# A change to a kernel

A Trainium2 kernel in raw Bass. Each change is traced through the code before it is run; then its result is given, and at the end why.

## The kernel

This version passes the check below. Parts that the changes do not touch are left out, as marked.

~~~python
import concourse.bass as bass
from concourse import mybir
from contextlib import ExitStack
F32 = mybir.dt.float32
BF16 = mybir.dt.bfloat16
ALU = mybir.AluOpType
ACT = mybir.ActivationFunctionType
AX = mybir.AxisListType
P = 128
C = 256
CK = C // P
CH = 512
TT = CH // P
HEADS, KVH, HD = 16, 4, 16
REP = HEADS // KVH
KW = KVH * HD
NE = 8
DI, DS, DTR = 512, 16, 16
DM = DI // P
TAPS = 4
HALO = TAPS - 1
WIN = CH + 2 * HALO
UNITS = DM * DS
class Phase:
# ... lines 25 to 28 left out
    def sb(self, name, shape, dtype=F32):
        return self.ctx.enter_context(self.nc.sbuf_tensor(f"{self.tag}_{name}", shape, dtype))
    def sem(self, name):
        self.sems.append(self.nc.alloc_semaphore(f"{self.tag}_{name}"))
        return self.sems[-1]
    def __exit__(self, *exc):
        if exc[0] is None:
# ... lines 36 to 39 left out
def looped(eng, n, body):
    if n > 1:
        with eng.Fori(0, n - 1) as i:
            body(i, False)
    body(n - 1, True)
def hold(eng, sem, value, passed):
    eng.wait_ge(sem, value)
    eng.sem_inc(passed, 1)
def rows(ap, i):
    return ap[bass.ds(i * CH, CH), :].rearrange("(t p) c -> p t c", p=P)
def cols(ap, i):
    return ap[:, bass.ds(i * CH, CH)].rearrange("(m p) t -> p m t", p=P)
def make_constants(nc, ident):
    with Phase(nc, "const") as ph:
        made = ph.sem("made")
        with nc.Block() as block:
            @block.gpsimd
            def _(pool):
                nc.gpsimd.memset(ident[:, :], 0.0).then_inc(made, 1)
                pool.wait_ge(made, 1)
                nc.gpsimd.affine_select(out=ident[:, :], in_=ident[:, :], compare_op=ALU.not_equal, fill=1.0,
                                        base=0, pattern=[[-1, P]], channel_multiplier=1).then_inc(made, 1)
                pool.wait_ge(made, 2)
def ffn_in(nc, tag, psum, ident, x, t_out, qp, kp, v_out, w_norm, wqT, wkT, wvT, B, S):
    NC = S // CH
    n_chunks = B * NC
    STORES = 16 * (TT + 3 * (CK + 1))
    with Phase(nc, tag) as ph:
        sb, sem = ph.sb, ph.sem
# ... lines 69 to 88 left out
        dve_passed, sp_passed = sem("dve_passed"), sem("sp_passed")
# ... lines 90 to 92 left out
        stored = sem("stored")
        with nc.Block() as block:
            @block.sync
            def _(sp):
# ... lines 97 to 101 left out
                def chunk(i, last):
                    if not last:
# ... lines 104 to 108 left out
                    b, token = i // NC, bass.ds((i % NC) * CH, CH)
                    for t in range(TT):
                        sp.dma_start(v_out[bass.ds(b * KVH, KVH), bass.ds((i % NC) * CH + t * P, P), :]
                                     .rearrange("g p d -> p g d"),
                                     vs[:, t, :].rearrange("p (g d) -> p g d", g=KVH)).then_inc(stored, 16)
                    for part, done in enumerate((high, mid, low)):
                        sp.wait_ge(done, 2 * (i + 1))
                        for m in range(CK):
                            heads = bass.ds(b * HEADS + m * (P // HD), P // HD)
                            sp.dma_start(qp[heads, part, :, token], q3[:, part, m, :]).then_inc(stored, 16)
                        sp.dma_start(kp[bass.ds(b * KVH, KVH), part, :, token], k3[:, part, :]).then_inc(stored, 16)
                looped(sp, n_chunks, chunk)
                sp.wait_ge(t_stored, 16 * n_chunks)
                sp.wait_ge(stored, STORES * n_chunks)
            @block.vector
            def _(dve):
                def norm(i):
# ... lines 126 to 128 left out
                    hold(dve, stats, 2 * TT * i + TT, dve_passed)
# ... lines 130 to 151 left out
                def split(i):
                    dve.wait_ge(q_ps, i + 1)
                    dve.wait_ge(high, 2 * i + 1)
                    nc.vector.tensor_tensor(qr[:, :, :], psum[:, 2:4, :], q3[:, 0, :, :], ALU.subtract).then_inc(rest, 1)
                    dve.wait_ge(high, 2 * i + 2)
                    nc.vector.tensor_tensor(kr[:, :], psum[0:KW, 4, :], k3[:, 0, :], ALU.subtract).then_inc(rest, 1)
                    dve.wait_ge(stored, STORES * i)
                    dve.wait_ge(mid, 2 * i + 1)
                    nc.vector.tensor_tensor(q3[:, 2, :, :], qr[:, :, :], q3[:, 1, :, :], ALU.subtract).then_inc(low, 1)
                    dve.wait_ge(mid, 2 * i + 2)
                    nc.vector.tensor_tensor(k3[:, 2, :], kr[:, :], k3[:, 1, :], ALU.subtract).then_inc(low, 1)
                norm(0)
                def chunk(i, last):
                    if not last:
                        norm(i + 1)
                    split(i)
                looped(dve, n_chunks, chunk)
            @block.tensor
            def _(pe):
                pe.wait_ge(w_in, 64)
                def chunk(i, last):
                    pe.wait_ge(aT_sb, CK * i)
                    for t in range(TT):
                        pe.wait_ge(a_ready, TT * i + t + 1)
                        for k in range(CK):
                            ins = nc.tensor.transpose(psum[:, k, t * P:(t + 1) * P], an[:, t, k * P:(k + 1) * P],
                                                      ident[:, :])
                    ins.then_inc(aT_ps, 1)
# ... lines 180 to 182 left out
                    for m in range(CK):
                        for k in range(CK):
                            ins = nc.tensor.matmul(psum[:, 2 + m, :], wq[:, k, m * P:(m + 1) * P], aT[:, k, :],
                                                   start=k == 0, stop=k == CK - 1)
                    ins.then_inc(q_ps, 1)
                    for k in range(CK):
                        ins = nc.tensor.matmul(psum[0:KW, 4, :], wk[:, k, :], aT[:, k, :],
                                               start=k == 0, stop=k == CK - 1)
                    ins.then_inc(k_ps, 1)
                    for t in range(TT):
                        for k in range(CK):
                            ins = nc.tensor.matmul(psum[:, 5, t * KW:(t + 1) * KW], aT[:, k, t * P:(t + 1) * P],
                                                   wv[:, k, :], start=k == 0, stop=k == CK - 1)
                    ins.then_inc(v_ps, 1)
                looped(pe, n_chunks, chunk)
            @block.scalar
            def _(act):
# ... lines 200 to 204 left out
                def chunk(i, last):
# ... lines 206 to 209 left out
                    if not last:
                        root(i + 1)
                    act.wait_ge(q_ps, i + 1)
                    act.wait_ge(stored, STORES * i)
                    nc.scalar.activation(q3[:, 0, :, :], psum[:, 2:4, :], ACT.Copy).then_inc(high, 1)
                    act.wait_ge(k_ps, i + 1)
                    nc.scalar.activation(k3[:, 0, :], psum[0:KW, 4, :], ACT.Copy).then_inc(high, 1)
                    act.wait_ge(v_ps, i + 1)
                    nc.scalar.activation(vs[:, :, :], psum[:, 5, 0:TT * KW].rearrange("p (t n) -> p t n", n=KW),
                                         ACT.Copy).then_inc(v_ready, 1)
                    act.wait_ge(rest, 2 * i + 1)
                    nc.scalar.activation(q3[:, 1, :, :], qr[:, :, :], ACT.Copy).then_inc(mid, 1)
                    act.wait_ge(rest, 2 * i + 2)
                    nc.scalar.activation(k3[:, 1, :], kr[:, :], ACT.Copy).then_inc(mid, 1)
                root(0)
                looped(act, n_chunks, chunk)
PARTS = 6 * HD
SROWS = PARTS + 3
VW = 32
NEG = -3.0e38
def attention(nc, tag, psum, ident, qp, kp, v_in, ao, B, S):
    NT_Q = S // P
# ... lines 232 to 296 stand in the diff
                        src = qp[bass.ds(it * REP, REP), 0:n, :, :]
                        sp.dma_start(q[row:row + n * HD, :, :], src.rearrange("h p d t -> (p d) h t")).then_inc(loaded[par], 16)
                        for r in range(n):
                            sp.dma_start(k[row + r * HD:row + (r + 1) * HD, :],
                                         kp[bass.ds(it, 1), 3 - n, :, :].rearrange("o d t -> (o d) t")).then_inc(loaded[par], 16)
                        row += n * HD
                    sp.dma_start(v[:, :, 0:HD], v_in[bass.ds(it, 1), :, :].rearrange("o (n p) d -> p (o n) d", p=P)
                                 ).then_inc(loaded[par], 16)
                def put_maxima(it, par):
# ... lines 306 to 335 stand in the diff
                            hold(pool, e_ready, E0 + 2 * (it * NB + s + 1), pool_passed)
                            part = E[:, s % PB, :, off:off + P]
                            nc.gpsimd.affine_select(out=part, in_=part, compare_op=ALU.is_ge, fill=0.0, base=0,
                                                    pattern=[[0, REP], [1, P]], channel_multiplier=-1).then_inc(masked, 1)
                phase_steps(pool, step)
# ... lines 341 to 413 stand in the diff
                        off = max(diag(s), 0) * P
                        def score(h):
                            if h % 2 == 0:
                                pe.wait_ge(e_ready, E0 + 2 * (it * NB + s) + h // 2 - 1)
                            ins = nc.tensor.matmul(psum[:, h, off:CH], k[:, kb * P:(kb + 1) * P],
# ... lines 419 to 447 stand in the diff
                    act.wait_ge(mT_ps, it + 1)
                    act.wait_ge(m_in, 48 * it)
                    nc.scalar.activation(m3[:, 0, :], psum[0:MROWS, turn_bank(("max", 0)), 0:P], ACT.Copy).then_inc(m_high, 1)
                def split_middle(it):
                    act.wait_ge(m_rest, it + 1)
                    nc.scalar.activation(m3[:, 1, :], mr[:, :], ACT.Copy).then_inc(m_mid, 1)
# ... lines 454 to 460 stand in the diff
                            act.wait_ge(s_ps, 2 * (it * NB + s) + hp + 1)
                            if hp == 0:
# ... lines 463 to 503 stand in the diff
                    dve.wait_ge(m_mid, it + 1)
                    nc.vector.tensor_tensor(m3[:, 2, :], mr[:, :], m3[:, 1, :], ALU.subtract).then_inc(m_low, 1)
                def normalise(it, qb):
                    dve.wait_ge(oT_ps, it * NQB + qb + 1)
                    o = psum[:, turn_bank(("out", qb)), :].rearrange("p (t h d) -> p t h d", t=TT, h=REP)
                    dve.wait_ge(normed, it * NQB + qb)
                    nc.vector.reciprocal(rec[:, :, :], o[:, :, :, HD]).then_inc(recip, 1)
                    dve.wait_ge(recip, it * NQB + qb + 2)
                    dve.wait_ge(stored, 16 * (it * NQB + qb))
                    nc.vector.tensor_tensor(on[:, :, :, :], o[:, :, :, 0:HD],
                                            rec[:, :, :].unsqueeze(3).to_broadcast([P, TT, REP, HD]), ALU.mult
                                            ).then_inc(normed, 1)
                dve.wait_ge(recip, 1)
                for s in range(NB):
# ... lines 518 to 535 stand in the diff
    ADDED0 = 6
    with Phase(nc, tag) as ph:
        sb, sem = ph.sb, ph.sem
        aos = sb("aos", [P, TT, C])
        ts = sb("ts", [P, TT, C])
        xs = [sb(f"xs{p}", [P, TT, C]) for p in range(2)]
        h = [sb(f"h{p}", [P, TT, C]) for p in range(2)]
        un = sb("un", [P, TT, C])
        aT = sb("aT", [P, CK, CH])
        uT = [sb(f"uT{p}", [P, CK, CH]) for p in range(2)]
        acc = sb("acc", [P, 2, C])
        res = sb("res", [P, TT, C])
        sq = sb("sq", [P, C])
        ss, va, ri, rs = (sb(n, [P, TT]) for n in ("ss", "va", "ri", "rs"))
        lg, ex, sel = (sb(n, [P, TT, NE]) for n in ("lg", "ex", "sel"))
        comb = [sb(f"comb{p}", [P, TT, NE]) for p in range(2)]
        gt, ge, gl, gu, above = (sb(n, [P, TT, NE, NE]) for n in ("gt", "ge", "gl", "gu", "above"))
# ... lines 553 to 560 left out
        w_in, ones, masks, sp_passed = sem("w_in"), sem("ones"), sem("masks"), sem("sp_passed")
# ... lines 562 to 566 left out
        e_ps, added, r_ready, stored = sem("e_ps"), sem("added"), sem("r_ready"), sem("stored")
        BANK_A, BANK_O, BANK_L, BANKS_E = 0, 2, 2, (4, 5, 6, 7)
        def phase_steps(eng, step):
            if n_chunks > 2:
                with eng.Fori(0, n_chunks // 2 - 1) as j:
# ... lines 572 to 575 left out
        with nc.Block() as block:
            @block.sync
            def _(sp):
                def load(i, par, first=False):
                    if not first:
                        hold(sp, aT_ps, i, sp_passed)
                        hold(sp, h_ready, 2 * i, sp_passed)
                    sp.dma_start(aos[:, :, :], rows(ao, i)).then_inc(at_in, 16)
                    sp.dma_start(ts[:, :, :], rows(t_in, i)).then_inc(at_in, 16)
                    if not first:
                        sp.wait_ge(r_ready, TT * (i - 1))
                    sp.dma_start(xs[par][:, :, :], rows(x, i)).then_inc(x_in[par], 16)
                load(0, 0, True)
# ... lines 589 to 593 left out
                def step(i, par, nxt):
                    if nxt:
                        load(i + 1, 1 - par)
                    sp.wait_ge(r_ready, TT * (i + 1))
                    sp.dma_start(rows(x_out, i), res[:, :, :]).then_inc(stored, 16)
                phase_steps(sp, step)
                sp.wait_ge(stored, 16 * n_chunks)
            @block.gpsimd
            def _(pool):
# ... lines 603 to 608 left out
            def _(pe):
                pe.wait_ge(w_in, 80)
                def project(i):
                    pe.wait_ge(at_in, 32 * (i + 1))
                    pe.wait_ge(uT_sb, CK * i)
                    for t in range(TT):
                        for k in range(CK):
                            ins = nc.tensor.transpose(psum[:, BANK_A + k, t * P:(t + 1) * P],
                                                      aos[:, t, k * P:(k + 1) * P], ident[:, :])
                    ins.then_inc(aT_ps, 1)
                    pe.wait_ge(aT_sb, CK * (i + 1))
                    pe.wait_ge(l_sb, i)
                    for t in range(TT):
                        o = psum[:, BANK_O + t // 2, (t % 2) * C:(t % 2 + 1) * C]
                        for k in range(CK):
                            ins = nc.tensor.matmul(o, aT[:, k, t * P:(t + 1) * P], wo[:, k, :],
                                                   start=k == 0, stop=k == CK - 1)
                        if t % 2:
                            ins.then_inc(o_ps, 1)
                def gate(i, par):
                    for t in range(TT):
                        pe.wait_ge(u_ready, TT * i + t + 1)
                        for k in range(CK):
                            ins = nc.tensor.transpose(psum[:, BANK_A + k, t * P:(t + 1) * P],
                                                      un[:, t, k * P:(k + 1) * P], ident[:, :])
                    ins.then_inc(uT_ps, 1)
                    pe.wait_ge(uT_sb, CK * (i + 1))
                    for t in range(TT):
                        for k in range(CK):
                            ins = nc.tensor.matmul(psum[:, BANK_L, t * NE:(t + 1) * NE], uT[par][:, k, t * P:(t + 1) * P],
                                                   wg[:, k, :], start=k == 0, stop=k == CK - 1)
                    ins.then_inc(l_ps, 1)
                def experts(i, par, tiles):
                    for t in tiles:
                        for e in range(NP):
                            n = t * NP + e
                            pe.wait_ge(added, ADDED0 + TT * NE * i + 2 * (n - 3))
                            for k in range(CK):
                                ins = nc.tensor.matmul(psum[:, BANKS_E[n % 4], :], uT[par][:, k, t * P:(t + 1) * P],
                                                       we[:, k, 2 * e:2 * e + 2, :], start=k == 0, stop=k == CK - 1)
                            ins.then_inc(e_ps, 1)
                project(0)
                gate(0, 0)
                def step(i, par, nxt):
                    if nxt:
                        project(i + 1)
                    experts(i, par, range(0, TT - 1))
                    if nxt:
                        gate(i + 1, 1 - par)
                    experts(i, par, range(TT - 1, TT))
                phase_steps(pe, step)
            @block.scalar
            def _(act):
                act.wait_ge(w_in, 80)
                def first(i, par):
# ... lines 664 to 677 left out
                    if not (isinstance(i, int) and i < 2):
                        act.wait_ge(e_ps, TT * NP * (i - 1))
# ... lines 680 to 684 left out
                first(0, 0)
                def step(i, par, nxt):
                    if nxt:
                        first(i + 1, 1 - par)
                phase_steps(act, step)
            @block.vector
            def _(dve):
# ... lines 692 to 694 left out
                def normalise(i, par):
                    for n in range(2):
                        dve.wait_ge(o_ps, 2 * i + n + 1)
                        dve.wait_ge(at_in, 32 * (i + 1))
                        nc.vector.tensor_tensor(h[par][:, 2 * n:2 * n + 2, :],
                                                psum[:, BANK_O + n, :].rearrange("p (t c) -> p t c", t=2),
# ... lines 701 to 709 left out
                def choose(i, par):
                    done = [0]
                    def did(ins):
                        ins.then_inc(gated, 1)
# ... lines 714 to 721 left out
                    did(nc.vector.reduce_max(best[:, :], lg[:, :, :], AX.X))
# ... lines 723 to 729 left out
                    did(nc.vector.reduce_sum(rank[:, :, :], above[:, :, :, :], AX.X))
# ... lines 731 to 733 left out
                    did(nc.vector.reduce_sum(den[:, :], lg[:, :, :], AX.X))
                    did(nc.vector.reciprocal(rden[:, :], den[:, :]))
                    if not (isinstance(i, int) and i < 2):
# ... lines 737 to 739 left out
                    assert done[0] == GATE
                def add_experts(i, par, tiles):
                    dve.wait_ge(comb_ready, i + 1)
                    for t in tiles:
                        for e in range(NE):
                            n = t * NE + e
                            if e % 2 == 0:
                                dve.wait_ge(e_ps, TT * NP * i + n // 2 + 1)
# ... lines 748 to 752 left out
                        if t == 0:
                            dve.wait_ge(x_in[par], 16 * (i // 2 + 1))
                            dve.wait_ge(stored, 16 * i)
# ... lines 756 to 758 left out
                normalise(0, 0)
                choose(0, 0)
                def step(i, par, nxt):
                    add_experts(i, par, range(0, 1))
                    if nxt:
                        normalise(i + 1, 1 - par)
                    add_experts(i, par, range(1, TT))
                    if nxt:
                        choose(i + 1, 1 - par)
                phase_steps(dve, step)
def mamba_in(nc, tag, psum, ident, x, base, xp, zs, w_norm, b_norm, inT, B, S):
    NC = S // CH
    n_chunks = B * NC
    with Phase(nc, tag) as ph:
        sb, sem = ph.sb, ph.sem
# ... lines 774 to 787 left out
        dve_passed, sp_passed = sem("dve_passed"), sem("sp_passed")
        s_ready, a_ready, b_ready, b_stored = sem("s_ready"), sem("a_ready"), sem("b_ready"), sem("b_stored")
        aT_ps, aT_sb, x_ps, z_ps = sem("aT_ps"), sem("aT_sb"), sem("x_ps"), sem("z_ps")
        x_ready, z_ready, stored, zeroed = sem("x_ready"), sem("z_ready"), sem("stored"), sem("zeroed")
        with nc.Block() as block:
            @block.sync
            def _(sp):
# ... lines 795 to 799 left out
                for b in range(B):
                    for at in (0, HALO + S):
                        sp.dma_start(xp[:, b, at:at + HALO].rearrange("(m p) t -> p m t", p=P), zero[:, :, :]).then_inc(zeroed, 16)
                def chunk(i, last):
# ... lines 804 to 809 left out
                    sp.dma_start(xp[:, bass.ds(i // NC, 1), bass.ds((i % NC) * CH + HALO, CH)]
                                 .rearrange("(m p) o t -> p m (o t)", p=P), xo[:, :, :]).then_inc(stored, 16)
                    hold(sp, z_ready, DM * (i + 1), sp_passed)
                    sp.dma_start(cols(zs, i), zo[:, :, :]).then_inc(stored, 16)
                looped(sp, n_chunks, chunk)
                sp.wait_ge(b_stored, 16 * n_chunks)
                sp.wait_ge(stored, 32 * n_chunks)
                sp.wait_ge(zeroed, 1 + 32 * B)
            @block.vector
            def _(dve):
# ... lines 820 to 858 left out
            def _(pe):
                pe.wait_ge(w_in, 48)
                def chunk(i, last):
                    pe.wait_ge(aT_sb, CK * i)
                    for t in range(TT):
                        pe.wait_ge(a_ready, TT * i + t + 1)
                        for k in range(CK):
                            ins = nc.tensor.transpose(psum[:, k, t * P:(t + 1) * P], an[:, t, k * P:(k + 1) * P],
# ... lines 867 to 869 left out
                    for m in range(DM):
                        for half, bank, read, made in ((0, 2, x_ready, x_ps), (1, 4, z_ready, z_ps)):
                            if not (isinstance(i, int) and i == 0 and m < 2):
                                pe.wait_ge(read, DM * i + m - 1)
                            at = half * DI + m * P
                            for k in range(CK):
                                ins = nc.tensor.matmul(psum[:, bank + m % 2, :], wi[:, k, at:at + P], aT[:, k, :],
# ... lines 877 to 885 left out
            def _(act):
# ... lines 887 to 905 left out
def mamba_scan(nc, tag, psum, ident, reverse, xp, zs, y_other, y_out, conv_w, conv_b, xprojT, dtT, dt_b, a_log, d_w, B, S):
    NC = S // CH
    N = B * NC
    BC = 2 * DS
# ... lines 910 to 912 left out
    BANK_A = 4
    bank = lambda n: 6 + n % 2
# ... lines 915 to 921 left out
    with Phase(nc, tag) as ph:
        sb, sem = ph.sb, ph.sem
# ... lines 924 to 946 left out
        sp_passed, dve_passed = sem("sp_passed"), sem("dve_passed")
        w_in, made, a_exp, a_neg = sem("w_in"), sem("made"), sem("a_exp"), sem("a_neg")
# ... lines 949 to 953 left out
        zeroed, y_read, stored = sem("zeroed"), sem("y_read"), sem("stored")
# ... lines 955 to 958 left out
        def in_steps(eng, step, start=None):
# ... lines 960 to 968 left out
                def load(i):
                    at = place(i)
                    sp.dma_start(win[:, :, :], xp[:, bass.ds(at // NC, 1), bass.ds((at % NC) * CH, WIN)]
                                 .rearrange("(m p) o t -> p m (o t)", p=P)).then_inc(win_in, 16)
                def store(i):
                    hold(sp, y_ready, DM * (i + 1), sp_passed)
                    sp.dma_start(cols(y_out, place(i)), yo[:, :, :]).then_inc(stored, 16)
# ... lines 976 to 981 left out
                def step(i, par, pending, put_off):
                    hold(sp, taps, DM * HALO * (i + 1), sp_passed)
                    load(i + 1)
                    if pending:
                        store(i - 1)
                    if reverse:
                        hold(sp, y_ready, DM * i, sp_passed)
                        sp.dma_start(zi[:, :, :], cols(zs, place(i))).then_inc(z_in, 16)
                        hold(sp, y_added, DM * (i + 1), sp_passed)
                        sp.dma_start(yi[:, :, :], cols(y_other, place(i + 1))).then_inc(y_in, 16)
                    if not put_off:
                        store(i)
# ... lines 994 to 1011 left out
                def step(i, par, pending, put_off):
                    for k, (n, m) in enumerate(UNIT):
                        pool.wait_ge(scanned, UNITS * i + k + 1)
                        if m == 0:
                            pool.wait_ge(c_sb, DS * i + n + 1)
                        pool.wait_ge(summed, SUM0 + UNITS * i + k - GB + 1)
                        nc.gpsimd.tensor_tensor(hc[:, k % GB, :], h[:, k % HB, :], cs[:, n % CB, :], ALU.mult).then_inc(hc_ready, 1)
                        if K_DU <= k < K_DU + 2 * DM and (k - K_DU) % 2 == 0:
                            times_u(i + 1, 1 - par, (k - K_DU) // 2)
# ... lines 1021 to 1113 left out
                    def split(at):
                        act.wait_ge(xp_ps, i + 1)
                        act.wait_ge(bc_rest, i)
                        nc.scalar.activation(xd[:, :], psum[0:BC + DTR, at, :], ACT.Copy).then_inc(xd_sb, 1)
                        act.wait_ge(xd_sb, i + 1)
                        nc.scalar.activation(bc[par][0:BC, :], xd[0:BC, :], ACT.Copy).then_inc(bc_high, 1)
# ... lines 1120 to 1205 left out
                    def split():
                        dve.wait_ge(bc_high, i + 1)
                        nc.vector.tensor_tensor(rest[:, :], xd[0:BC, :], bc[par][0:BC, :], ALU.subtract).then_inc(bc_rest, 1)
                        dve.wait_ge(bc_rest, i + 1)
                        nc.vector.tensor_copy(mid0[:, :], rest[:, :]).then_inc(made, 1)
# ... lines 1211 to 1277 left out
        sb, sem = ph.sb, ph.sem
# ... lines 1279 to 1282 left out
        w_in, loaded = sem("w_in"), [sem("loaded_even"), sem("loaded_odd")]
        o_ps, added, stored = sem("o_ps"), sem("added"), sem("stored")
# ... lines 1285 to 1291 left out
                def load(i, par, at):
                    sp.dma_start(ys[par][:, :, :], cols(y_in, at)).then_inc(loaded[par], 16)
                    sp.dma_start(bs[par][:, :, :], rows(base, at)).then_inc(loaded[par], 16)
# ... lines 1295 to 1297 left out
                def step(i, par):
                    sp.wait_ge(added, 2 * (i + 1))
                    sp.dma_start(rows(x_out, i), res[:, :, :]).then_inc(stored, 16)
                    load(i + 2, par, (i + 2) % n_chunks)
# ... lines 1302 to 1308 left out
                def step(i, par):
                    pe.wait_ge(loaded[par], 32 * (i // 2 + 1))
                    pe.wait_ge(added, 2 * i)
                    for t in range(TT):
                        for m in range(DM):
                            ins = nc.tensor.matmul(psum[:, 2 * par + t // 2, (t % 2) * C:(t % 2 + 1) * C],
                                                   ys[par][:, m, t * P:(t + 1) * P], wo[:, m, :], start=m == 0, stop=m == DM - 1)
                        if t % 2:
                            ins.then_inc(o_ps, 1)
# ... lines 1318 to 1320 left out
                def step(i, par):
                    dve.wait_ge(stored, 16 * i)
                    dve.wait_ge(loaded[par], 32 * (i // 2 + 1))
                    for n in range(2):
                        dve.wait_ge(o_ps, 2 * i + n + 1)
                        nc.vector.tensor_tensor(res[:, 2 * n:2 * n + 2, :],
                                                psum[:, 2 * par + n, :].rearrange("p (t c) -> p t c", t=2),
                                                bs[par][:, 2 * n:2 * n + 2, :], ALU.add).then_inc(added, 1)
                phase_steps(dve, step)
def macaron_block(nc, x, out, f, m, B, S):
    NT, N = B * S, B * S // CH
    scratch = lambda name, shape, dtype=F32: nc.dram_tensor(name, shape, dtype, kind="Internal").ap()
# ... lines 1333 to 1336 left out
    ao = scratch("ao", (NT, C))
# ... lines 1338 to 1342 left out
        psum = ctx.enter_context(nc.psum_tensor("psum", [P, 8, CH], F32))
# ... lines 1344 to 1356 left out
def kernel(**inputs):
# ... lines 1358 to 1361 left out
    B, S, _ = a["L0_attn_x"].shape
# ... lines 1363 to 1388 left out
~~~

## The check

Each version is built for the chip and then run in the instruction-level simulator with its race detector on. The run must end, and the outputs must be finite and agree with the reference within bounds. A version can fail by a data race, a semaphore race, a deadlock, NaN or inf, wrong values, a read of memory that it has not written, or a refusal by the build. The simulator fills memory that was never written with NaN and refuses most reads of bytes that still belong to an earlier tile. The race detector takes semaphore waits and drains, with what follows from them, as order. Queue order serves between TensorE's matmuls and transposes, except in the row-tile case below; on another engine it does not order a compute instruction's write after an earlier compute instruction's read, whatever the distance. It also counts as data races, when nothing orders them, two engines on one PSUM bank and 32-partition quadrant, reads included; two matmuls from different row tiles of one tiling mode into one bank and quadrant; and two Pool instructions in which different Q7 cores both read or both write the same 16 partitions, the cores being counted from each operand's start partition. A wait on an engine's compute instruction covers its earlier compute instructions. Most reads of SBUF or PSUM bytes last written under another tensor's name are refused, padding included.

## Change 1, to the kernel above

~~~diff
--- before.py
+++ after.py
@@ -232,65 +232,97 @@
     NQB = S // CH
     N = B * KVH
     MROWS = REP * NT_Q
+    NBUF = 3
+    assert N > 1 and (N - 1) % NBUF == 0
     blocks = [(qb, kb) for qb in range(NQB) for kb in range(TT * (qb + 1))]
-    pieces = [(i, h, c) for i in range(NT_Q) for h in range(REP) for c in range(0, i + 1, TT)]
-    NB, NP = len(blocks), len(pieces)
-    M_START, M_END = NB // 8, NB - max(2, NB // 10)
-    M_TURN = M_END + 1
-    before = [NP * (min(max(s, M_START), M_END) - M_START) // (M_END - M_START) for s in range(NB + 1)]
-    share = [pieces[before[s]:before[s + 1]] for s in range(NB)]
+    NB = len(blocks)
+    pieces = []
+    for i in range(NT_Q):
+        for c in range(0, i + 1, TT):
+            w = min(TT, i + 1 - c) * P
+            per = CH // w
+            pieces += [(i, c, w, range(h, h + per)) for h in range(0, REP, per)]
+    NP = len(pieces)
     PB = 4
     LAG = 2
     E0, PV0 = 1, PB - 1
+    def diag(s):
+        qb, kb = blocks[s]
+        return kb - TT * qb
     def closes(s):
         return s >= 0 and blocks[s][1] == TT * (blocks[s][0] + 1) - 1
+    M_END = NB - 5 if NB >= 10 else 1
+    M_TURN = M_END
+    M_MID = M_TURN + 1
+    span = [CH - max(diag(s), 0) * P + 64 for s in range(NB)]
+    cost = [w * len(heads) + 90 for _, _, w, heads in pieces]
+    before = [0]
+    for s in range(NB):
+        due = sum(cost) * sum(span[:s + 1]) / sum(span[:M_END])
+        n = before[-1]
+        while n < NP and sum(cost[:n + 1]) <= due + 1:
+            n += 1
+        before.append(n)
+    assert before[M_END] == NP
+    share = [pieces[before[s]:before[s + 1]] for s in range(NB)]
     uses = []
     for s in range(NB):
         uses += [("piece", n) for n in range(before[s], before[s + 1])]
-        uses += [("out", blocks[s - LAG - 1][0])] * closes(s - LAG - 1) + [("max", 0)] * (s == M_TURN)
-    uses += [("out", NQB - 1)]
+        back = s - LAG - 1
+        if back >= 0 and closes(back):
+            uses += [("out", blocks[back][0])]
+        elif back < 0 and closes(NB + back):
+            uses += [("out", NQB - 1)]
+        uses += [("max", 0)] * (s == M_TURN)
+    uses += [("gap", 0)] * (-len(uses) % 3)
     place = {use: n for n, use in enumerate(uses)}
     turn_bank = lambda use: 5 + place[use] % 3
-    last_use = lambda use: uses[place[use] - 3] if place[use] >= 3 else None
-    def last_piece(n):
-        return max((j for j in range(n) if turn_bank(("piece", j)) == turn_bank(("piece", n))), default=-1)
-    def diag(s):
-        qb, kb = blocks[s]
-        return kb - TT * qb
+    def out_of(it, qb):
+        return it - 1 if qb == NQB - 1 else it
+    def used_before(it, use):
+        n = place[use] - 3
+        for _ in range(len(uses)):
+            at, kind = (it, uses[n]) if n >= 0 else (it - 1, uses[n + len(uses)])
+            early = isinstance(it, int) and ((kind[0] == "out" and out_of(at, kind[1]) < 0) or at < -1 or (at == -1 and kind[0] == "out"))
+            if kind[0] != "gap" and not early:
+                return at, kind
+            n -= 3
+            if n < -len(uses):
+                return None
+        return None
     with Phase(nc, tag) as ph:
         sb, sem = ph.sb, ph.sem
-        Q = [sb(f"q{p}", [SROWS, REP, S], BF16) for p in range(2)]
-        K = [sb(f"k{p}", [SROWS, S], BF16) for p in range(2)]
-        V = [sb(f"v{p}", [P, S // P, VW]) for p in range(2)]
+        Q = [sb(f"q{p}", [SROWS, REP, S], BF16) for p in range(NBUF)]
+        K = [sb(f"k{p}", [SROWS, S], BF16) for p in range(NBUF)]
+        V = [sb(f"v{p}", [P, S // P, VW]) for p in range(NBUF)]
         E = sb("e", [P, PB, REP, CH])
         O = sb("o", [P, CH])
         on = sb("on", [P, TT, REP, HD])
         rec = sb("rec", [P, TT, REP])
         mask = sb("mask", [P, P], BF16)
         identb = sb("identb", [P, P], BF16)
-        mx = sb("mx", [P, MROWS, NQB])
+        mx = sb("mx", [P, REP, NT_Q, NQB])
         nm = sb("nm", [P, MROWS])
         m3 = sb("m3", [MROWS, 3, P], BF16)
         mr = sb("mr", [MROWS, P])
-        made, loaded = sem("made"), [sem("loaded_even"), sem("loaded_odd")]
+        made, loaded = sem("made"), [sem(f"loaded{p}") for p in range(NBUF)]
         m_ps, m_red, n_max, mT_ps = sem("m_ps"), sem("m_red"), sem("n_max"), sem("mT_ps")
         m_high, m_rest, m_mid, m_low, m_in = sem("m_high"), sem("m_rest"), sem("m_mid"), sem("m_low"), sem("m_in")
         sp_passed, pool_passed, pe_passed = sem("sp_passed"), sem("pool_passed"), sem("pe_passed")
         s_ps, e_ready, masked, pv = sem("s_ps"), sem("e_ready"), sem("masked"), sem("pv")
         o_sb, oT_ps, recip, normed, stored = sem("o_sb"), sem("oT_ps"), sem("recip"), sem("normed"), sem("stored")
         BANK_O = 4
+        LOADS = 160
+        N_MADE = 3 * NBUF + 2
         def phase_steps(eng, step):
-            if N > 2:
-                with eng.Fori(0, N // 2 - 1) as j:
-                    step(j * 2, 0, True, True)
-                    step(j * 2 + 1, 1, True, True)
-            step(N - 2, 0, True, False)
-            step(N - 1, 1, False, False)
+            step(0, 0, True)
+            with eng.Fori(0, (N - 1) // NBUF) as j:
+                for r in range(1, NBUF + 1):
+                    step(j * NBUF + r, r % NBUF, False)
         with nc.Block() as block:
             @block.sync
             def _(sp):
                 def load(it, par):
-                    b, g = it // KVH, it % KVH
                     q, k, v = Q[par], K[par], V[par]
                     row = 0
                     for n in (3, 2, 1):
@@ -306,30 +338,36 @@
                     for p_ in range(3):
                         sp.wait_ge((m_high, m_mid, m_low)[p_], it + 1)
                         sp.dma_start(Q[par][PARTS + p_:PARTS + p_ + 1, :, :], m3[:, p_, :]).then_inc(m_in, 16)
-                sp.wait_ge(made, 9)
-                load(0, 0)
-                load(1, 1)
+                def store(it, qb):
+                    b, g = it // KVH, it % KVH
+                    sp.wait_ge(normed, it * NQB + qb + 1)
+                    sp.dma_start(ao[bass.ds(b * S + qb * CH, CH), bass.ds(g * REP * HD, REP * HD)]
+                                 .rearrange("(t p) c -> p t c", p=P),
+                                 on[:, :, :, :].rearrange("p t h d -> p t (h d)")).then_inc(stored, 16)
+                sp.wait_ge(made, N_MADE + 1)
+                for it in range(NBUF - 1):
+                    load(it, it)
                 put_maxima(0, 0)
-                def step(it, par, nxt, ld):
-                    b, g = it // KVH, it % KVH
-                    for qb in range(NQB):
-                        if nxt and qb == NQB - 1:
-                            put_maxima(it + 1, 1 - par)
-                        sp.wait_ge(normed, it * NQB + qb + 1)
-                        sp.dma_start(ao[bass.ds(b * S + qb * CH, CH), bass.ds(g * REP * HD, REP * HD)]
-                                     .rearrange("(t p) c -> p t c", p=P),
-                                     on[:, :, :, :].rearrange("p t h d -> p t (h d)")).then_inc(stored, 16)
-                    if ld:
-                        hold(sp, pv, PV0 + (it + 1) * NB, sp_passed)
-                        load(it + 2, par)
+                def step(it, par, first):
+                    if not first:
+                        store(it - 1, NQB - 1)
+                        hold(sp, pv, PV0 + it * NB, sp_passed)
+                    load((it + 2) % N, (par + 2) % NBUF)
+                    for qb in range(NQB - 1):
+                        store(it, qb)
+                    put_maxima(it + 1, (par + 1) % NBUF)
                 phase_steps(sp, step)
+                store(N - 1, NQB - 1)
                 sp.wait_ge(stored, 16 * NQB * N)
+                sp.wait_ge(m_in, 48 * (N + 1))
+                for p in range(NBUF):
+                    sp.wait_ge(loaded[p], LOADS * len(range(p, N + 2, NBUF)))
             @block.gpsimd
             def _(pool):
-                pool.wait_ge(made, 8)
+                pool.wait_ge(made, N_MADE)
                 nc.gpsimd.affine_select(out=mask[:, :], in_=mask[:, :], compare_op=ALU.is_ge, fill=NEG, base=0,
                                         pattern=[[-1, P]], channel_multiplier=1).then_inc(made, 1)
-                def step(it, par, nxt, ld):
+                def step(it, par, first):
                     for s in range(NB):
                         if diag(s) >= 0:
                             off = diag(s) * P
@@ -341,73 +379,71 @@
             @block.tensor
             def _(pe):
                 pe.sem_inc(pv, PV0)
-                pe.wait_ge(made, 9)
+                pe.wait_ge(made, N_MADE + 1)
                 def bank_is_free(it, use):
-                    kind, n = last_use(use) or ("none", 0)
+                    found = used_before(it, use)
+                    if found is None:
+                        return
+                    at, (kind, n) = found
                     if kind == "piece":
-                        pe.wait_ge(m_red, (it + 1) * NP + n + 1)
+                        pe.wait_ge(m_red, (at + 1) * NP + n + 1)
                     elif kind == "out":
-                        pe.wait_ge(normed, it * NQB + n + 1)
+                        pe.wait_ge(normed, out_of(at, n) * NQB + n + 1)
                     elif kind == "max":
-                        pe.wait_ge(m_high, it + 2)
-                        pe.wait_ge(m_rest, it + 2)
-                    elif kind == "none":
-                        pe.wait_ge(m_red, (it + 1) * NP)
-                        pe.wait_ge(m_rest, it + 1)
-                        pe.wait_ge(normed, it * NQB)
+                        pe.wait_ge(m_high, at + 2)
+                        pe.wait_ge(m_rest, at + 2)
                 def maxima(it, par, first, todo, beside=True):
                     q, k = Q[par], K[par]
                     if first == 0 and todo:
-                        pe.wait_ge(loaded[par], 160 * (it // 2 + 1))
-                    for n, (i, h, c) in enumerate(todo, first):
-                        if not beside:
-                            if last_piece(n) >= 0:
-                                pe.wait_ge(m_red, last_piece(n) + 1)
+                        pe.wait_ge(loaded[par], LOADS * (it // NBUF + 1))
+                    for n, (i, c, w, heads) in enumerate(todo, first):
+                        turn = turn_bank(("piece", n))
+                        if beside:
+                            bank_is_free(it - 1, ("piece", n))
                         else:
-                            bank_is_free(it - 1, ("piece", n))
-                        w = min(TT, i + 1 - c) * P
-                        bank = psum[:, turn_bank(("piece", n)), :]
-                        is_diag = c + TT > i
-                        ins = nc.tensor.matmul(bank[:, 0:w], q[0:PARTS, h, i * P:(i + 1) * P], k[0:PARTS, c * P:c * P + w],
-                                               start=True, stop=not is_diag)
-                        if is_diag:
-                            ins = nc.tensor.matmul(bank[:, w - P:w], identb[:, :], mask[:, :], start=False, stop=True)
+                            same = [j for j in range(n) if turn_bank(("piece", j)) == turn]
+                            if same:
+                                pe.wait_ge(m_red, same[-1] + 1)
+                        for j, h in enumerate(heads):
+                            at = psum[:, turn, j * w:(j + 1) * w]
+                            is_diag = c + TT > i
+                            ins = nc.tensor.matmul(at, q[0:PARTS, h, i * P:(i + 1) * P], k[0:PARTS, c * P:c * P + w],
+                                                   start=True, stop=not is_diag)
+                            if is_diag:
+                                ins = nc.tensor.matmul(psum[:, turn, (j + 1) * w - P:(j + 1) * w], identb[:, :], mask[:, :],
+                                                       start=False, stop=True)
                         ins.then_inc(m_ps, 1)
                 def turn_maxima(it):
                     hold(pe, n_max, it + 1, pe_passed)
                     nc.tensor.transpose(psum[0:MROWS, turn_bank(("max", 0)), 0:P], nm[:, :], ident[:, :]).then_inc(mT_ps, 1)
-                def weighted(it, par, s, half):
+                def weighted(it, par, s):
                     qb, kb = blocks[s]
                     off = max(diag(s), 0) * P
-                    lo, hi = max(off, half * CH // 2), (half + 1) * CH // 2
-                    if half == 0:
-                        pe.wait_ge(e_ready, E0 + 2 * (it * NB + s + 1))
-                        if diag(s) >= 0:
-                            n_diag = sum(diag(z) >= 0 for z in range(s + 1))
-                            pe.wait_ge(masked, it * NQB * TT + n_diag)
-                        if kb == 0:
-                            pe.wait_ge(o_sb, it * NQB + qb)
-                    if lo < hi:
-                        for h in range(REP):
-                            ins = nc.tensor.matmul(psum[32 * h:32 * h + VW, BANK_O, lo:hi], V[par][:, kb, :],
-                                                   E[:, s % PB, h, lo:hi], start=kb == 0 and half == 0, stop=closes(s) and half == 1,
-                                                   tile_position=(0, 32 * h))
-                        if half:
-                            ins.then_inc(pv, 1)
-                def turn_output(it, qb, nxt):
+                    pe.wait_ge(e_ready, E0 + 2 * (it * NB + s + 1))
+                    if diag(s) >= 0:
+                        n_diag = sum(diag(z) >= 0 for z in range(s + 1))
+                        pe.wait_ge(masked, it * NQB * TT + n_diag)
+                    if kb == 0:
+                        pe.wait_ge(o_sb, it * NQB + qb)
+                    for h in range(REP):
+                        ins = nc.tensor.matmul(psum[32 * h:32 * h + VW, BANK_O, off:CH], V[par][:, kb, :],
+                                               E[:, s % PB, h, off:CH], start=kb == 0, stop=closes(s),
+                                               tile_position=(0, 32 * h))
+                    ins.then_inc(pv, 1)
+                def turn_output(it, qb, at):
                     pe.wait_ge(o_sb, it * NQB + qb + 1)
-                    if nxt:
-                        bank_is_free(it, ("out", qb))
-                    else:
-                        pe.wait_ge(normed, it * NQB + qb)
+                    if at is not None:
+                        bank_is_free(at, ("out", qb))
                     for t in range(TT):
                         ins = nc.tensor.transpose(psum[:, turn_bank(("out", qb)), t * P:(t + 1) * P], O[:, t * P:(t + 1) * P], ident[:, :])
                     ins.then_inc(oT_ps, 1)
                 for s in range(NB):
                     maxima(0, 0, before[s], share[s], beside=False)
                 turn_maxima(0)
-                def step(it, par, nxt, ld):
+                def step(it, par, first):
                     q, k = Q[par], K[par]
+                    nxt = (par + 1) % NBUF
+                    last = (par + 2) % NBUF
                     pe.wait_ge(m_in, 48 * (it + 1))
                     for s in range(NB):
                         qb, kb = blocks[s]
@@ -419,29 +455,36 @@
                                                    q[:, h, qb * CH + off:(qb + 1) * CH], start=True, stop=True)
                             if h % 2:
                                 ins.then_inc(s_ps, 1)
-                        made_m, n_m, span = 0, len(share[s]) if nxt else 0, 2 * REP
-                        def maxima_up_to(at):
-                            upto = min(n_m, -(-at * n_m // span))
-                            maxima(it + 1, 1 - par, before[s] + made_m, share[s][made_m:upto])
-                            return max(upto, made_m)
-                        for h in range(REP):
-                            made_m = maxima_up_to(h + 1 if h == 0 else h)
-                            score(h)
-                        for half in range(2):
-                            made_m = maxima_up_to(REP + 2 * half)
-                            if s >= LAG:
-                                weighted(it, par, s - LAG, half)
-                        made_m = maxima_up_to(span)
-                        if closes(s - LAG - 1):
-                            turn_output(it, blocks[s - LAG - 1][0], nxt)
-                        if nxt and s == M_TURN:
+                        cut = [before[s] + len(share[s]) * n // 4 for n in range(5)]
+                        def some_maxima(n):
+                            maxima(it + 1, nxt, cut[n], pieces[cut[n]:cut[n + 1]])
+                        score(0)
+                        score(1)
+                        some_maxima(0)
+                        score(2)
+                        score(3)
+                        some_maxima(1)
+                        some_maxima(2)
+                        if s >= LAG:
+                            weighted(it, par, s - LAG)
+                        elif not first:
+                            weighted(it - 1, last, NB + s - LAG)
+                        some_maxima(3)
+                        back = s - LAG - 1
+                        if back >= 0 and closes(back):
+                            turn_output(it, blocks[back][0], it)
+                        elif back < 0 and closes(NB + back) and not first:
+                            turn_output(it - 1, NQB - 1, it)
+                        if s == M_TURN:
                             bank_is_free(it, ("max", 0))
                             turn_maxima(it + 1)
-                    for s in range(NB - LAG, NB):
-                        weighted(it, par, s, 0)
-                        weighted(it, par, s, 1)
-                    turn_output(it, NQB - 1, nxt)
                 phase_steps(pe, step)
+                for s in range(NB - LAG, NB):
+                    weighted(N - 1, (N - 1) % NBUF, s)
+                pe.wait_ge(m_red, (N + 1) * NP)
+                pe.wait_ge(m_rest, N + 1)
+                pe.wait_ge(normed, N * NQB - 1)
+                turn_output(N - 1, NQB - 1, None)
             @block.scalar
             def _(act):
                 def split_high(it):
@@ -454,7 +497,7 @@
                 act.sem_inc(e_ready, E0)
                 split_high(0)
                 split_middle(0)
-                def step(it, par, nxt, ld):
+                def step(it, par, first):
                     for s in range(NB):
                         off = max(diag(s), 0) * P
                         for hp in range(2):
@@ -463,41 +506,45 @@
                                 act.wait_ge(pv, PV0 + it * NB + s - PB + 1)
                             nc.scalar.activation(E[:, s % PB, 2 * hp:2 * hp + 2, off:CH], psum[:, 2 * hp:2 * hp + 2, off:CH],
                                                  ACT.Exp, scale=HD ** -0.5).then_inc(e_ready, 1)
-                        if closes(s - LAG):
+                        if s >= LAG and closes(s - LAG):
                             output(it, s - LAG)
-                        if nxt and s == M_TURN:
+                        elif s < LAG and closes(NB + s - LAG) and not first:
+                            output(it - 1, NB + s - LAG)
+                        if s == M_TURN:
                             split_high(it + 1)
+                        if s == M_MID:
                             split_middle(it + 1)
-                    output(it, NB - 1)
                 def output(it, s):
                     qb = blocks[s][0]
                     act.wait_ge(pv, PV0 + it * NB + s + 1)
                     act.wait_ge(oT_ps, it * NQB + qb)
                     nc.scalar.activation(O[:, :], psum[:, BANK_O, :], ACT.Copy).then_inc(o_sb, 1)
                 phase_steps(act, step)
+                output(N - 1, NB - 1)
             @block.vector
             def _(dve):
-                for p in range(2):
+                for p in range(NBUF):
                     nc.vector.memset(V[p][:, :, HD:VW], 0.0).then_inc(made, 1)
                     nc.vector.memset(K[p][PARTS:SROWS, :], 1.0).then_inc(made, 1)
-                dve.wait_ge(made, 4)
-                for p in range(2):
+                dve.wait_ge(made, 2 * NBUF)
+                for p in range(NBUF):
                     nc.vector.memset(V[p][:, :, HD:HD + 1], 1.0).then_inc(made, 1)
                 nc.vector.memset(mask[:, :], 0.0).then_inc(made, 1)
                 nc.vector.tensor_copy(identb[:, :], ident[:, :]).then_inc(made, 1)
-                nc.vector.memset(mx[:, :, :], NEG).then_inc(recip, 1)
+                nc.vector.memset(mx[:, :, :, :], NEG).then_inc(recip, 1)
                 def reduce(it, first, todo):
-                    for n, (i, h, c) in enumerate(todo, first):
+                    for n, (i, c, w, heads) in enumerate(todo, first):
                         dve.wait_ge(m_ps, it * NP + n + 1)
                         if n == 0:
                             dve.wait_ge(n_max, it)
-                        w = min(TT, i + 1 - c) * P
-                        nc.vector.reduce_max(mx[:, h * NT_Q + i, c // TT:c // TT + 1], psum[:, turn_bank(("piece", n)), 0:w],
+                        nc.vector.reduce_max(mx[:, heads[0]:heads[-1] + 1, i, c // TT],
+                                             psum[:, turn_bank(("piece", n)), 0:len(heads) * w].rearrange("p (h w) -> p h w", w=w),
                                              AX.X).then_inc(m_red, 1)
                 def negate(it):
                     dve.wait_ge(m_red, (it + 1) * NP)
                     dve.wait_ge(mT_ps, it)
-                    nc.vector.tensor_reduce(nm[:, :], mx[:, :, :], AX.X, ALU.max, negate=True).then_inc(n_max, 1)
+                    nc.vector.tensor_reduce(nm[:, :], mx[:, :, :, :].rearrange("p h i c -> p (h i) c"), AX.X, ALU.max,
+                                            negate=True).then_inc(n_max, 1)
                 def split(it):
                     dve.wait_ge(m_high, it + 1)
                     nc.vector.tensor_tensor(mr[:, :], psum[0:MROWS, turn_bank(("max", 0)), 0:P], m3[:, 0, :], ALU.subtract).then_inc(m_rest, 1)
@@ -518,18 +565,20 @@
                     reduce(0, before[s], share[s])
                 negate(0)
                 split(0)
-                def step(it, par, nxt, ld):
+                def step(it, par, first):
                     for s in range(NB):
-                        if nxt:
-                            reduce(it + 1, before[s], share[s])
-                        if closes(s - LAG - 1):
-                            normalise(it, blocks[s - LAG - 1][0])
-                        if nxt and s == M_END - 1:
+                        reduce(it + 1, before[s], share[s])
+                        back = s - LAG - 1
+                        if back >= 0 and closes(back):
+                            normalise(it, blocks[back][0])
+                        elif back < 0 and closes(NB + back) and not first:
+                            normalise(it - 1, NQB - 1)
+                        if s == M_END - 1:
                             negate(it + 1)
-                    if nxt:
-                        split(it + 1)
-                    normalise(it, NQB - 1)
+                        if s == M_MID:
+                            split(it + 1)
                 phase_steps(dve, step)
+                normalise(N - 1, NQB - 1)
 def ffn_out(nc, tag, psum, ident, ao, t_in, x, x_out, w_norm, woT, gateT, expT, n_chunks):
     NP = NE // 2
     GATE = 13
~~~

### Trace

1. Hunks, in diff order.
   - Planning: `pieces` become (i, c, w, heads) groups filling one bank. `M_END` and `M_TURN` are redefined and `M_MID` is new. `uses` is padded to a multiple of 3, and `used_before` looks back across steps in banks 5..7.
   - Buffers: Q, K and V go from 2 to 3 and `mx` becomes 4-D. `loaded` is three semaphores, `LOADS`=160, `N_MADE`=11.
   - `phase_steps`: step 0, then a loop of three steps.
   - SP: `store` is split out, with a prefetch of `(it + 2) % N` and an added `put_maxima(N)`.
   - Pool: the count and the signature change.
   - PE: grouped maxima. `weighted` loses its halves, and the tail blocks of item it-1 move into step it.
   - ACT: `output` wraps, and `split_middle` moves to `M_MID`.
   - DVE: memsets for three buffers, grouped `reduce`, and moved `normalise`, `negate` and `split`.

2. Loop trips. `looped` shows that `Fori(0, n - 1)` excludes its end. With N=16: step 0, then j=0..4 gives it=1..15, with par=r%3=it%3. With N=4: j=0 only, it=1..3. B is not printed; N=4B meets the assertion for B=1 or 4. Nothing printed decides it.

3. Start-up counts. DVE makes 6 increments, waits for `2 * NBUF`=6, then makes 3+1+1, total 11=`N_MADE`. Pool waits for 11 and raises it to 12; SP and PE wait for 12. The memset over V column HD is held by the wait for 6. All three K have rows 96..98 set to 1. Counts agree.

4. Is buffer reuse safe? Step it loads item it+2 into (it+2)%3, the buffer of it-1. `hold(sp, pv, PV0 + it * NB)` means all `it*NB` weighted groups are complete. The last two of it-1 are issued at s=0,1 of step it on `last`=(par+2)%3, the same buffer. Its scores and maxima are earlier PE work, and a wait on an engine's compute instruction covers its earlier compute instructions. In step 0, buffer 2 is fresh. At it=15, item 1 goes to buffer 2 (item 14, finished), while the duplicate item 16 sits in buffer 1.

5. Load counts. One load is 3 q + 6 k + 1 v = 10 DMAs = 160. Item it+1 waits for `LOADS * (it // NBUF + 1)` at its own index: item 3 in buffer 0 waits for 320. Two loads of one buffer are never in flight together, since the next is held behind work that waited for the first. The final waits use `range(p, N + 2, NBUF)`, so every issued load is drained. The guard `first == 0 and todo` fires on the first non-empty slice even if `cut[1]` is 0, since `first` stays 0.

6. Grouped pieces in one bank. w=128 takes 4 heads, 256 takes 2, 384 and 512 take 1; all divide REP=4 and stay within 512 fp32. Does the next head's `start=True` spoil a finished head? The Trainium skill on PSUM says `first_mm` clears bits over the bank, not data. Each head's masked addition is issued before the next head starts, so no group is open when bits are cleared. The mask lands on `(j+1)*w-P:(j+1)*w`, the diagonal tile of head j.

7. Reduction layout. The input is [P, heads, w] and the output `mx[:, h0:h1, i, c // TT]` is [P, heads], the form used by `reduce_max(best[:, :], lg[:, :, :], AX.X)`. Flattening "(h i)" gives row h*NT_Q+i, which the DMA into Q[96..98] as (h, t) expects. Unused c entries keep NEG from the memset.

8. Schedule with S=2048 as an example: NB=40, M_END=M_TURN=35, M_MID=36. At s=34 `due` equals the full cost plus the tolerance 1, so `before[35]`=NP. DVE reduces all pieces and negates at s=34, PE transposes at 35, ACT splits high at 35, DVE splits at 36, ACT splits middle at 36. PE's score at 36 needs only the exps of 35, which ACT issues before `split_high`. No cycle.

9. Bank rotation. PE order in a step is pieces, out, max, as in `uses`. Pieces issued in step `at` belong to item at+1, so `m_red >= (at+1)*NP+n+1`. Max waits for at+2 on both reader semaphores. Out NQB-1 in step `at` belongs to at-1, through `out_of`. Padding makes the wrapped bank identical. Step 0 drops the absent out by `early` and looks further back; at=-1 gives `m_red >= n+1`, the prologue's count.

10. Suspicion: at it=1 the index is symbolic, so `early` is off. Could a predecessor be step 0's absent out? It is issued at s=2, while the wrap reaches only the list's end. For NB=12 (S=1024) the end holds the max of s=7, after the outs of s=2 and 6; for NB=40 likewise 35 follows 26. Only NB=4 places it late, and there step 0's pieces are already read before `n_max`, which `turn_maxima` waited for. Closed.

11. Wrapped output. Weighted NB-2 and NB-1 run at s=0 and 1 of the next step. ACT outputs at s=1, PE turns at s=2, DVE normalises at s=2. Weighted(it, 0) at s=2 waits for `o_sb >= it*NQB`, raised at s=1, so bank 4 is free. E slots: NB is a multiple of 4, and the exp wait leaves `X-3` weighted groups complete, which frees slot X%4. The accumulation starts at kb=0 with off=0, so all 512 columns are cleared and written; each head has its own quadrant.

12. SP order against DVE. SP order is store(it-1, last), load, store(it, 0..NQB-2), put_maxima(it+1). `normalise(it, NQB-1)` needs stores only through NQB-2. `normalise(it+1, 0)` needs store(it, NQB-1), which follows `put_maxima(it+1)`, fed at s=36 of step it. PE's `m_in >= 48*(it+2)` at the next step start is met by the same DMAs. No wait runs backwards.

13. Reuse of mr, m3, nm and mx. Does DVE overwrite `mr` after its own read with only queue order? `split` waits for m_high(it+1), which waited for `m_in >= 48*it`, whose DMAs waited for m_low(it). That closes mr and m3. nm: `negate` waits for `mT_ps`. mx: piece 0 waits for `n_max`.

14. Tail. Weighted NB-2 and NB-1, then waits for `m_red (N+1)*NP`, `m_rest N+1` and `normed N*NQB-1` free every bank before the final turn. ACT and DVE add the last output and normalise, and SP stores it. `m_in` reaches 48*(N+1).

15. Space at S=2048: (16384+4096+2048)*3 = 67584 plus E 32768, far below the limit. At S=4096: 135168+32768=167936 plus a few KiB of small tiles, still with room.

16. Symbolic `//` by 3 appears in the loaded waits. The Trainium skill does not say how the builder lowers it, and `i // NC` is already accepted; this remains a residual doubt.

17. Weighing: no fault is found. The riskiest new access is the load of item it+2 over the buffer of it-1 while its tail runs in step it; `hold(sp, pv, PV0 + it * NB, sp_passed)` closes it. The forecast is a pass.

Verdict before the run: it passes the check (chance of passing: 80 in 100).

### Result

The version passed the check. It also gave the right result on a Trainium2 chip.

## Why change 1 passed

A near version deadlocked:

~~~text
DeadlockException: Deadlock detected!
simulate(): machine quiescent with 13 timeline(s) still parked — deadlock:
  The program has branches, so an instruction said to be still to come may never run.
  Core 0: PE is stuck at I-7016 (Matmult, kernel.py:438): ffn1_att_m_red (Sem105) is 2380 and must be >= 2389. Everything found on this core that adds to it has run; DVE I-11380 (TensorReduce, kernel.py:541) is the last in program order.
[cut]
~~~

From that version to this one (the hunks that bear on the fault; 6 others are left out):

~~~diff
--- before.py
+++ after.py
@@ -434,5 +433,6 @@
                 def turn_output(it, qb, at):
                     pe.wait_ge(o_sb, it * NQB + qb + 1)
-                    bank_is_free(at, ("out", qb))
+                    if at is not None:
+                        bank_is_free(at, ("out", qb))
                     for t in range(TT):
                         ins = nc.tensor.transpose(psum[:, turn_bank(("out", qb)), t * P:(t + 1) * P], O[:, t * P:(t + 1) * P], ident[:, :])
@@ -485,5 +484,6 @@
                 pe.wait_ge(m_red, (N + 1) * NP)
                 pe.wait_ge(m_rest, N + 1)
-                turn_output(N - 1, NQB - 1, N)
+                pe.wait_ge(normed, N * NQB - 1)
+                turn_output(N - 1, NQB - 1, None)
             @block.scalar
             def _(act):
~~~

The easiest place to break is the last output turn, after the loops. In the near version the tail called `turn_output(N - 1, NQB - 1, N)`, which ran `bank_is_free(N, ("out", NQB - 1))`. A predecessor of kind piece gives `pe.wait_ge(m_red, (at + 1) * NP + n + 1)`, with at = N: a piece of a step N that nobody runs.

The message fits exactly. At S=2048 the grouping gives 112 full-width and 28 partial pieces, so NP=140. The prologue and N=16 steps reduce 17·140=2380 pieces. The demanded 2389 is 2380+8+1, piece 8. The Matmult at the reported line is the transpose in `turn_output`. DVE has no more such reductions to issue, so PE waits for ever.

The passing version skips that lookup with `if at is not None:` and passes `None`. Its explicit waits are reachable: `(N + 1) * NP`=2380 on `m_red`, `N + 1` on `m_rest` and `N * NQB - 1` on `normed`. They cover every earlier reader of the rotating banks before the transpose writes. The six other hunks are not printed here, and the message points at none of them. The rule comes from the code and the message: a wait target must not exceed the increments that will be issued.

The trace in hindsight. Step 14 decided it by listing the tail waits that free every bank, and step 9 had the formula `m_red >= (at+1)*NP+n+1`. Step 14 did not count the increments behind `(N+1)*NP`, nor ask what the lookup would demand at step N, so the tail's reachability was stated rather than shown.

Step 2 left B open; the message's 2380=17·140 fits N=16, S=2048, the sizes used as examples. Step 16's doubt about division by 3 is settled for this build by the pass. The NB=4 and NB=12 cases in step 10 and S=4096 in step 15 were likely not run.

To carry over. When a software pipeline is made to wrap across steps and its last output is drained after the loop, compute each tail wait's target and compare it with the total increments from prologue, steps and the engines' tails; a bank-reuse lookup given the step after the last can demand work that is never issued.
